# Grouping the score and by-key matmuls into longer interleaved bursts: the schedule in `order()` and the tensor engine's handling of S and ST entries

A Trainium2 kernel in raw Bass, reviewed for correctness before it was run.

## The reference

~~~python
import numpy as np
import jax
import jax.numpy as jnp
def _softmax(x, axis=-1):
    return jax.nn.softmax(x, axis=axis)
def _gelu(x):
    return jax.nn.gelu(x, approximate=True)
def _silu(x):
    return jax.nn.silu(x)
def _sigmoid(x):
    return jax.nn.sigmoid(x)
def _layernorm(x, axis=-1, eps=1e-05):
    m = jnp.mean(x, axis=axis, keepdims=True)
    v = jnp.var(x, axis=axis, keepdims=True)
    return (x - m) / jnp.sqrt(v + eps)
def _scatter_add(tgt, idx, src, axis=0):
    return tgt.at[idx].add(src)
def _segment_sum(src, seg, n):
    return jax.ops.segment_sum(src, seg, n)
kernel_name = 'mk_xattn_ffn_d1_seqx_r8_c8a8ea'
def setup_inputs(seed: int=0):
    np.random.seed(seed)
    _w = jnp.asarray
    def _rec_inputs():
        import jax
        import jax.numpy as jnp
        _rk = jax.random.key(seed)
        x = 7.22e-05 + 1 * jax.random.normal(jax.random.fold_in(_rk, 1), (4, 256, 256), jnp.float32)
        _lenS = 256 - jax.random.randint(jax.random.fold_in(_rk, 7), (4,), 0, max(1, 256 // 4) + 1, jnp.int32)
        _lenS2 = 256 - jax.random.randint(jax.random.fold_in(_rk, 8), (4,), 0, max(1, 256 // 4) + 1, jnp.int32)
        _ctx_1024P = jax.random.normal(jax.random.fold_in(_rk, 11), (4, 16, 128), jnp.float32)
        _ctx_1024c = jax.random.dirichlet(jax.random.fold_in(_rk, 511), 0.3 * jnp.ones((16,), jnp.float32), (4, 256))
        _ctx_1024t = jnp.einsum('bsk,bkd->bsd', _ctx_1024c, _ctx_1024P)
        _ctx_1024t = _ctx_1024t * jax.lax.rsqrt(jnp.mean(jnp.square(_ctx_1024t)) + 1e-12) * 0.953939
        ctx_1024 = -1.39393e-06 + 0.999914 * (_ctx_1024t + 0.3 * jax.random.normal(jax.random.fold_in(_rk, 611), (4, 256, 128), jnp.float32))
        fside_BxSx2_0 = jax.random.uniform(jax.random.fold_in(_rk, 12), (4, 256, 2), jnp.float32, 0.0, 0.999707)
        return (x, ctx_1024, fside_BxSx2_0)
    x, ctx_1024, fside_BxSx2_0 = _rec_inputs()
    def _L0_xattn_setup():
        import jax, jax.numpy as jnp
        import numpy as np
        DIM = 256
        CTX_DIM = 128
        N_HEADS = 32
        HEAD_DIM = DIM // N_HEADS
        POS_DIM = 2
        B, N, CTXN = (2, 256, 256)
        ROPE_BASE = 10000.0
        def apply_axial_rope(x, pos):
            b, n, h, d = x.shape
            p = pos.shape[-1]
            dpa = d // p
            half = dpa // 2
            freqs = ROPE_BASE ** (-jnp.arange(half, dtype=x.dtype) / half)
            ang = pos[..., :, None] * freqs
            cos = jnp.cos(ang)[:, :, None, :, :]
            sin = jnp.sin(ang)[:, :, None, :, :]
            xr = x.reshape(b, n, h, p, half, 2)
            x1, x2 = (xr[..., 0], xr[..., 1])
            out = jnp.stack([x1 * cos - x2 * sin, x1 * sin + x2 * cos], axis=-1)
            return out.reshape(b, n, h, d)
        key = jax.random.key(seed)
        ks = jax.random.split(key, 8)
        x = jax.random.normal(ks[0], (B, N, DIM), jnp.float32)
        ctx = jax.random.normal(ks[1], (B, CTXN, CTX_DIM), jnp.float32)
        pos_map = jax.random.uniform(ks[2], (B, N, POS_DIM), jnp.float32)
        ctx_pos_map = jax.random.uniform(ks[3], (B, CTXN, POS_DIM), jnp.float32)
        Wq = jax.random.normal(ks[4], (DIM, DIM), jnp.float32) / np.sqrt(DIM)
        Wkv = jax.random.normal(ks[5], (CTX_DIM, 2 * DIM), jnp.float32) / np.sqrt(CTX_DIM)
        Wout = jax.random.normal(ks[6], (DIM, DIM), jnp.float32) / np.sqrt(DIM)
        bout = jnp.zeros((DIM,), jnp.float32)
        return {'x': x, 'ctx': ctx, 'pos_map': pos_map, 'ctx_pos_map': ctx_pos_map, 'Wq': Wq, 'Wkv': Wkv, 'Wout': Wout, 'bout': bout}
    _L0_xattn_all = _L0_xattn_setup()
    _L0_xattn_in = {k: v for k, v in _L0_xattn_all.items() if k in ('Wq', 'Wkv', 'Wout', 'bout')}
    del _L0_xattn_all
    def _L0_ffn_setup():
        import jax, jax.numpy as jnp
        import numpy as np
        HID = 256
        INTER = 1024
        NEXP = 8
        TOPK = 2
        EPS = 1e-05
        def _mock_fused_moe(x, selected_experts, routing_weights, expert_weight):
            y = jnp.einsum('bsh,hd->bsd', x, expert_weight)
            scale = routing_weights.sum(axis=-1, keepdims=True)
            return y * scale
        key = jax.random.key(seed)
        ks = jax.random.split(key, 6)
        s = lambda fan_in: 1.0 / np.sqrt(fan_in)
        return {'hidden_states': jax.random.normal(ks[0], (4, 512, HID), dtype=jnp.float32), 'gate_w': jax.random.uniform(ks[1], (HID, NEXP), jnp.float32, -s(HID), s(HID)), 'up_w': jax.random.uniform(ks[2], (HID, INTER), jnp.float32, -s(HID), s(HID)), 'down_w': jax.random.uniform(ks[3], (INTER, HID), jnp.float32, -s(INTER), s(INTER)), 'expert_weight': jax.random.normal(ks[4], (HID, HID), dtype=jnp.float32), 'ln_gamma': jnp.ones((HID,), jnp.float32), 'ln_beta': jnp.zeros((HID,), jnp.float32)}
    _L0_ffn_all = _L0_ffn_setup()
    _L0_ffn_in = {k: v for k, v in _L0_ffn_all.items() if k in ('gate_w', 'up_w', 'down_w', 'expert_weight', 'ln_gamma', 'ln_beta')}
    del _L0_ffn_all
    return {'x': x, 'ctx_1024': ctx_1024, 'fside_BxSx2_0': fside_BxSx2_0, 'L0_xattn_Wq': _L0_xattn_in['Wq'], 'L0_xattn_Wkv': _L0_xattn_in['Wkv'], 'L0_xattn_Wout': _L0_xattn_in['Wout'], 'L0_xattn_bout': _L0_xattn_in['bout'], 'L0_ffn_gate_w': _L0_ffn_in['gate_w'], 'L0_ffn_up_w': _L0_ffn_in['up_w'], 'L0_ffn_down_w': _L0_ffn_in['down_w'], 'L0_ffn_expert_weight': _L0_ffn_in['expert_weight'], 'L0_ffn_ln_gamma': _L0_ffn_in['ln_gamma'], 'L0_ffn_ln_beta': _L0_ffn_in['ln_beta']}
def reference(x, ctx_1024, fside_BxSx2_0, L0_xattn_Wq, L0_xattn_Wkv, L0_xattn_Wout, L0_xattn_bout, L0_ffn_gate_w, L0_ffn_up_w, L0_ffn_down_w, L0_ffn_expert_weight, L0_ffn_ln_gamma, L0_ffn_ln_beta):
    import jax
    import jax.numpy as jnp
    def _L0_xattn_ref(x, ctx, pos_map, ctx_pos_map, Wq, Wkv, Wout, bout):
        import jax, jax.numpy as jnp
        import numpy as np
        DIM = 256
        CTX_DIM = 128
        N_HEADS = 32
        HEAD_DIM = DIM // N_HEADS
        POS_DIM = 2
        B, N, CTXN = (2, 256, 256)
        ROPE_BASE = 10000.0
        def apply_axial_rope(x, pos):
            b, n, h, d = x.shape
            p = pos.shape[-1]
            dpa = d // p
            half = dpa // 2
            freqs = ROPE_BASE ** (-jnp.arange(half, dtype=x.dtype) / half)
            ang = pos[..., :, None] * freqs
            cos = jnp.cos(ang)[:, :, None, :, :]
            sin = jnp.sin(ang)[:, :, None, :, :]
            xr = x.reshape(b, n, h, p, half, 2)
            x1, x2 = (xr[..., 0], xr[..., 1])
            out = jnp.stack([x1 * cos - x2 * sin, x1 * sin + x2 * cos], axis=-1)
            return out.reshape(b, n, h, d)
        b, n, _ = x.shape
        ctx_n = ctx.shape[1]
        q = (x @ Wq).reshape(b, n, N_HEADS, HEAD_DIM)
        k, v = jnp.split(ctx @ Wkv, 2, axis=-1)
        k = k.reshape(b, ctx_n, N_HEADS, HEAD_DIM)
        v = v.reshape(b, ctx_n, N_HEADS, HEAD_DIM)
        q = apply_axial_rope(q, pos_map)
        k = apply_axial_rope(k, ctx_pos_map)
        scale = 1.0 / np.sqrt(HEAD_DIM).astype(np.float32)
        logits = jnp.einsum('bqhd,bkhd->bhqk', q, k) * scale
        w = jax.nn.softmax(logits, axis=-1)
        attn = jnp.einsum('bhqk,bkhd->bqhd', w, v)
        attn = attn.reshape(b, n, N_HEADS * HEAD_DIM)
        return attn @ Wout + bout
    def _L0_ffn_ref(hidden_states, gate_w, up_w, down_w, expert_weight, ln_gamma, ln_beta):
        import jax, jax.numpy as jnp
        import numpy as np
        HID = 256
        INTER = 1024
        NEXP = 8
        TOPK = 2
        EPS = 1e-05
        def _mock_fused_moe(x, selected_experts, routing_weights, expert_weight):
            y = jnp.einsum('bsh,hd->bsd', x, expert_weight)
            scale = routing_weights.sum(axis=-1, keepdims=True)
            return y * scale
        residuals = hidden_states
        logits = jnp.einsum('bsh,he->bse', hidden_states, gate_w)
        routing_weights, selected_experts = jax.lax.top_k(logits, TOPK)
        h = jnp.einsum('bsh,hi->bsi', residuals, up_w)
        h = jnp.square(jax.nn.relu(h))
        shared_out = jnp.einsum('bsi,ih->bsh', h, down_w)
        moe_out = _mock_fused_moe(hidden_states, selected_experts, routing_weights, expert_weight)
        y = shared_out + moe_out
        mu = y.mean(axis=-1, keepdims=True)
        var = jnp.mean(jnp.square(y - mu), axis=-1, keepdims=True)
        return (y - mu) * jax.lax.rsqrt(var + EPS) * ln_gamma + ln_beta
    x = x + _L0_xattn_ref(_layernorm(x, axis=-1), ctx_1024, fside_BxSx2_0, fside_BxSx2_0, L0_xattn_Wq, L0_xattn_Wkv, L0_xattn_Wout, L0_xattn_bout)
    x = x + _L0_ffn_ref(_layernorm(x, axis=-1), L0_ffn_gate_w, L0_ffn_up_w, L0_ffn_down_w, L0_ffn_expert_weight, L0_ffn_ln_gamma, L0_ffn_ln_beta)
    return x
_drawn_inputs = setup_inputs
def setup_inputs(seed=0):
    import zlib
    import numpy as np
    out = dict(_drawn_inputs(seed))
    spreads = {'L0_xattn_bout': (0.0, 0.1), 'L0_ffn_ln_gamma': (1.0, 0.2), 'L0_ffn_ln_beta': (0.0, 0.1)}
    factors = {'L0_ffn_up_w': 4.601, 'L0_ffn_down_w': 4.332}
    for name, (base, spread) in spreads.items():
        noise = np.random.default_rng([zlib.crc32(name.encode()), seed]).standard_normal(out[name].shape)
        drawn = base * np.exp(spread * noise) if base else spread * noise
        out[name] = jnp.asarray(drawn.astype(out[name].dtype))
    for name, factor in factors.items():
        out[name] = (out[name] * factor).astype(out[name].dtype)
    return out
~~~

## The kernel before

This version passed the check below.

Parts that the change does not touch are left out, as marked.

~~~python
import numpy as np
import concourse.bass as bass
from concourse import mybir
from contextlib import ExitStack
BEFORE = {"ln1a": -31, "ln1b": -29, "cT": -27.5, "K": -25.5, "xT": -23, "ks0": -19.5, "Q": -17.5,
          "ks1": -17, "ks2": -15, "V": -10.5, "ks3": -9, "qs0": -7, "qs1": -3.5, "qs2": -2, "qs3": -1.5}
BEFORE_0 = {"ks2": -7, "qs1": 2.5, "qs2": 3.5, "ks3": 5, "qs3": 9, "V": 9}
BEFORE_1 = {"ln1a": -25, "cT": -17, "K": -15.5, "ln1b": -12.5, "xT": -10, "Q": -9.5, "ks0": -9,
            "ks1": -7.5, "ks2": -6, "qs0": -3.5, "ks3": -3.5, "qs1": -2.5, "qs2": -1, "qs3": 1, "V": 3.5}
AFTER = {"o0": 51.5, "o1": 52.5, "aT0": 54.5, "W0": 55.5, "aT1": 56.5, "ln2a0": 58, "W1": 58.5,
         "ln2a1": 61.5, "ln2b0": 62, "ln2b1": 63, "x2T0": 63.5, "x2T1": 64.5, "E0": 65.5, "up0": 67,
         "E1": 67.5, "h0": 68, "up1": 70, "h1": 70.5, "up2": 74, "dn0": 76.5, "up3": 77, "h2": 79.5,
         "dn1": 81, "h3": 83, "dn2": 84, "dn3": 84.5, "ln3a0": 84.5, "ln3a1": 87, "ln3b0": 89.5,
         "ln3b1": 91}
AFTER_1 = {"o0": 51.5, "aT0": 53.5, "o1": 54, "aT1": 57, "W0": 59, "ln2a0": 60, "W1": 60, "ln2b0": 62,
           "ln2a1": 62, "x2T0": 63, "ln2b1": 63, "x2T1": 65, "up0": 67, "h0": 68, "up1": 68.5, "h1": 70,
           "up2": 70, "E0": 71, "dn0": 72.5, "E1": 74, "h2": 74.5, "up3": 74.5, "dn1": 76.5, "h3": 78.5,
           "dn2": 81, "dn3": 81.5, "ln3a0": 82.5, "ln3a1": 86.5, "ln3b0": 88.5, "ln3b1": 93}
LAST = {"o0": 148, "o1": 149, "aT0": 149, "W0": 153.5, "aT1": 154, "ln2a0": 154.5, "W1": 154.5,
        "ln2b0": 159, "ln2a1": 159.5, "x2T0": 160, "ln2b1": 160.5, "E0": 161, "x2T1": 161.5, "up0": 164.5,
        "up1": 164.5, "h0": 165, "E1": 165, "up2": 165.5, "h1": 166, "dn0": 168, "h2": 169, "up3": 170.5,
        "dn1": 171, "h3": 176, "dn2": 176, "dn3": 179.5, "ln3a0": 182, "ln3a1": 187.5, "ln3b0": 192.5,
        "ln3b1": 193.5}
BESIDE_LAST = {"aT0": 53, "W0": 55.5, "aT1": 57, "ln2a0": 58, "W1": 58, "ln2a1": 58, "ln2b0": 58.5,
               "ln2b1": 59.5, "x2T0": 60.5, "x2T1": 60.5, "up0": 63, "h0": 63.5, "E0": 64, "up1": 66,
               "E1": 69, "h1": 69, "dn0": 69, "up2": 70, "dn1": 71.5, "h2": 72, "up3": 73, "h3": 76.5,
               "dn2": 80.5, "dn3": 82, "ln3a0": 84, "ln3a1": 86.5, "ln3b0": 96, "ln3b1": 104.5}
WARM = {"cT": 1, "K": 3, "xT": 1, "Q": 10, "ks0": 15}
WARM_LAST = {"x2T0": 3, "up0": 1}
PIECE_SLOTS = {"up0": 1, "up1": 2, "up2": 6, "up3": 8.5, "out": 12, "down0": 13, "down1": 14.5,
               "down2": 18, "down3": 22.5, "expert": 23}
def order(batches, groups, lag):
    steps, window = batches * groups, 4 * groups
    out = [(w, 0) for w in ("cT", "ln1a", "ln1b", "K", "xT", "Q", "ks0", "ks1")] + [("qs0", 0)]
    background = [(at, w, 0) for w, at in BEFORE_0.items()]
    background += [(window + at, w, 1) for w, at in BEFORE_1.items()]
    background += [(window * b + at, w, b) for b in range(2, batches) for w, at in BEFORE.items()]
    background += [(window * b + at, w, b) for b in range(batches - 3) for w, at in AFTER.items()]
    background += [(window * (batches - 3) + at, w, batches - 3) for w, at in AFTER_1.items()]
    background += [(window * (batches - 2) + BESIDE_LAST.get(w, at), w, batches - 2) for w, at in AFTER.items()]
    background += [(at, w, batches - 1) for w, at in LAST.items()]
    background.sort(key=lambda item: item[0])
    for n in range(steps + lag + 2):
        q = n - lag
        for k in range(4):
            if 0 <= q < steps:
                out.append(("ST", q, k))
            if n < steps:
                out.append(("S", n, k))
            if k == 0 and n % 2 == 0 and 2 <= n <= steps:
                out.append(("MT", n // 2 - 1))
            while background and background[0][0] <= 4 * n + k and background[0][0] < 4 * (steps + lag + 1):
                _, w, b = background.pop(0)
                out.append((w, b))
        if 0 <= q - 1 < steps:
            out.append(("PV", q - 1))
    return out + [(w, b) for _, w, b in background]
def xattn_ffn_kernel(nc, x, ctx_in, pos, Wq, Wkv, Wout, bout, gate_w, up_w, down_w, expert_w,
                     gamma, beta, out):
    f32, f32r = mybir.dt.float32, mybir.dt.float32r
    ALU, ACT, AX = mybir.AluOpType, mybir.ActivationFunctionType, mybir.AxisListType
    P = 128
    B, N, D = x.shape
    CD = ctx_in.shape[2]
    H, HD = 32, 8
    T = N // P
    KC = D // P
    F = up_w.shape[1]
    FT = F // P
    E = gate_w.shape[1]
    HG = 4
    G = H // HG
    Q = P // HG
    EPS = 1e-5
    SCALE = float(1.0 / np.sqrt(np.float32(HD)))
    FREQ1 = float(np.float32(10000.0) ** np.float32(-0.5))
    LAG = 4
    HB = 2
    NS, NST = 2, 2
    UPS = KC * F // 512
    WS = UPS + 2
    MROW = 3 * HD
    ORDER = order(B, G, LAG)
    BANKED = ("cT", "K", "xT", "V", "Q", "ks", "qs", "o", "aT", "W", "x2T", "E", "up", "MT")
    TURN = {}
    for e in ORDER:
        if e[0].rstrip("0123") in BANKED or e[0] in BANKED:
            TURN[e] = len(TURN)
    SPLIT = {e: k for k, e in enumerate(e for e in ORDER if e[0].rstrip("01") in ("cT", "xT", "aT", "x2T"))}
    def by_token_uses(t):
        return [e for e in ORDER if e[0] in ("ln1b", "xT", f"o{t}", f"aT{t}", f"ln2b{t}", f"x2T{t}")]
    for t in range(T):
        uses = by_token_uses(t)
        assert all(w[1] == r[1] and (w[0][:2], r[0][:2]) in (("ln", "xT"), ("o" + str(t), "aT"), ("ln", "x2"))
                   for w, r in zip(uses[::2], uses[1::2])), "uses of the buffer in turn"
    with ExitStack() as stack:
        def sb(name, shape, dt=f32):
            return stack.enter_context(nc.sbuf_tensor(name, shape, dt))
        def bank(name):
            return stack.enter_context(nc.psum_tensor(name, [P, 512], f32))
        def sem(name):
            return stack.enter_context(nc.semaphore(name))
        x_sb = sb("x_sb", [P, B * T, D])
        c_sb = sb("c_sb", [P, 2 * T, CD])
        pos_sb = sb("pos_sb", [P, B * T, 2])
        wq = sb("wq", [P, 2, KC, D], f32r)
        wkv = sb("wkv", [P, 2, 1, 2 * D], f32r)
        wout = sb("wout", [P, 2, KC, D], f32r)
        up = sb("up", [P, 2, KC, F], f32r)
        expert = sb("expert", [P, 2, KC, D + E], f32r)
        down = sb("down", [P, 2, FT, D], f32r)
        bout_sb = sb("bout_sb", [P, D])
        gamma_sb = sb("gamma_sb", [P, D])
        beta_sb = sb("beta_sb", [P, D])
        ident = sb("ident", [P, P])
        neg_half = sb("neg_half", [P, T])
        table_probe = sb("table_probe", [P, T])
        cos8 = sb("cos8", [P, B * T, 8])
        sin8 = sb("sin8", [P, B * T, 8])
        stats = sb("stats", [P, T, 6])
        mv = sb("mv", [P, T, 2])
        var_eps = sb("var_eps", [P, T])
        rstd = sb("rstd", [P, T])
        xn = sb("by_token", [P, T, D])
        xnT = sb("xnT", [P, 2, KC, N], f32r)
        cT = sb("cT", [P, 2, 1, N], f32r)
        rot_c = sb("rot_c", [P, T, D])
        rot_s = sb("rot_s", [P, T, D])
        nat = [sb(f"nat{i}", [P, T, H, Q]) for i in range(2)]
        kstack = [sb(f"kstack{i}", [P, G, N], f32r) for i in range(2)]
        qstack = [sb(f"qstack{i}", [P, G, N], f32r) for i in range(2)]
        vaug = [sb(f"vaug{i}", [P, T, H // 2, 6 * HD]) for i in range(2)]
        mneg = [sb(f"mneg{i}", [P, T, 2, HG]) for i in range(2)]
        mnat = [sb(f"mnat{i}", [P, T, 2, HG * 2]) for i in range(2)]
        mT = [sb(f"mT{i}", [2 * HG * 2, N], f32r) for i in range(2)]
        probs = [sb(f"probs{i}", [P, HG, T, N]) for i in range(2)]
        oT = sb("oT", [P, G // 2, N])
# ... lines 138 to 159 left out
        A = 4 * B * T
# ... lines 161 to 187 left out
        nat_ready = [sem(f"nat_ready{i}") for i in range(2)]
        s_full, s_free, mnat_ready = sem("s_full"), sem("s_free"), sem("mnat_ready")
        m_sent = [sem(f"m_sent{i}") for i in range(2)]
        st_full, st_free, pv_done, oT_ready = sem("st_full"), sem("st_free"), sem("pv_done"), sem("oT_ready")
        route_ready = sem("route_ready")
        hi_ready, raw_hi, raw_lo = sem("hi_ready"), sem("raw_hi"), sem("raw_lo")
# ... lines 194 to 216 left out
        def stack_rows(eng, link, which, b):
# ... lines 218 to 220 left out
            if b >= 1:
                link(rotated)
            else:
                rotated.then_inc(rotated_ready, 1)
                eng.wait_ge(rotated_ready, which + 1)
            if b >= 1:
                eng.wait_ge(bg_full, full(("qs3" if which else "ks3", b - 1)))
            r = rot_c[:].rearrange("p t (h d) -> p (t h) d", d=HD)
            rows = nat[which][:].rearrange("p t h r -> p (t h) r")
            at = lambda k: rows[:, :, k * HD:(k + 1) * HD]
            hi, lo, again = (0, 1, 2) if which else (0, 2, 1)
            link(eng.tensor_scalar(at(hi).bitcast(f32r), r, 1.0, 0.0, ALU.mult, ALU.add))
            if b >= 1:
                eng.tensor_scalar(at(again).bitcast(f32r), r, 1.0, 0.0, ALU.mult, ALU.add)
            eng.tensor_tensor(at(lo).bitcast(f32r), r, at(hi), ALU.subtract).then_inc(nat_ready[which], 1)
        def squares(eng, e, j):
            h = whole[j % HB][:]
# ... lines 238 to 248 left out
        def inner_read(eng, b, j):
            if j >= 2:
                eng.wait_ge(dn_read, 3 * b + j - 1)
            elif b >= 1 and j == 0:
                eng.wait_ge(dn_read, 3 * b)
            elif b >= 1:
                eng.wait_ge(dn_full, b)
        PIECES = [(raw_up[k][:, c * 512:(c + 1) * 512], lambda i, k=k, c=c: up[:, i, k, c * 512:(c + 1) * 512],
# ... lines 257 to 261 left out
        piece_slots = [int(slot) for slot in PIECE_SLOTS.values()]
        assert len(set(piece_slots)) == len(PIECES) and piece_slots == sorted(piece_slots)
        later_loads = [(piece_slots[UPS - 1] + 2, "expert", weights_split, UPS)]
        later_loads += [(piece_slots[UPS + 1 + j - HB] + 2, j, down_split, j - HB + 1) for j in range(HB, FT // 2)]
        later_loads.sort(key=lambda item: item[0])
        def piece_at(e):
            if e[0] == "S" and 4 * e[1] + e[2] in piece_slots:
                return piece_slots.index(4 * e[1] + e[2])
        block = stack.enter_context(nc.Block())
        @block.sync
        def _(sp):
# ... lines 273 to 297 left out
            for v, t in ((bout, bout_sb), (gamma, gamma_sb), (beta, beta_sb)):
                sp.dma_start(t[:], v.rearrange("(a d) -> a d", a=1).broadcast_to((P, D))).then_inc(ld_vec, 16)
            for e in ORDER:
                while later_loads and e[0] == "S" and 4 * e[1] + e[2] >= later_loads[0][0]:
                    _, which, split, count = later_loads.pop(0)
                    sp.wait_ge(split, count)
                    if which == "expert":
                        sp.dma_start(raw_expert[:, :, 0:D], by_rows(expert_w)).then_inc(ld_expert, 16)
                        sp.dma_start(raw_expert[:, :, D:D + E], by_rows(gate_w)).then_inc(ld_expert, 16)
                    else:
                        load_down(which)
                if e[0] == "V" and e[1] + 2 < B:
                    sp.wait_ge(bg_full, full(("cT", e[1])))
                    load_context(e[1] + 2)
                if e[0] == "MT":
                    m = e[1]
                    b, g = step(2 * m)
                    taken(sp, e)
                    sp.wait_ge(s_full, 8 * (m + 1))
                    for s in range(2):
                        for part in range(2):
# ... lines 319 to 328 left out
        def _(pool):
# ... lines 330 to 341 left out
            def inverse_deviation(mean_var, plus_eps, result, ready, done, count):
                pool.wait_ge(ready, count + 1)
                link(pool.tensor_scalar(plus_eps, mean_var[:, :, 1], EPS, None, ALU.add))
                pool.tensor_tensor(result, plus_eps, neg_half[:, 0:result.shape[1]], ALU.pow).then_inc(done, 1)
            for e in ORDER:
                what, b = e[0], e[1]
                if what == "ln1a":
# ... lines 349 to 357 left out
                elif what in ("K", "Q"):
                    which = int(what == "Q")
                    if b >= 1:
                        taken(pool, e)
                        stack_rows(pool, link, which, b)
                    else:
                        pool.wait_ge(rotated_ready, which + 1)
                        rows = nat[which][:].rearrange("p t h r -> p (t h) r")
                        again = 2 if which else 1
                        pool.tensor_scalar(rows[:, :, again * HD:(again + 1) * HD].bitcast(f32r),
                                           rot_c[:].rearrange("p t (h d) -> p (t h) d", d=HD),
# ... lines 369 to 386 left out
                elif what == "x2T1":
                    pool.wait_ge(x2n_ready, T * (b + 1))
                    xv = x_sb[:, b * T:(b + 1) * T, :]
                    pool.tensor_tensor(xv, xv, beta_sb[:].unsqueeze(1).broadcast_to((P, T, D)), ALU.add)\
                        .then_inc(x2b_ready, 1)
                elif piece_at(e) is not None:
                    i = piece_at(e)
                    raw, parts, _, done = PIECES[i]
# ... lines 395 to 409 left out
        def _(act):
# ... lines 411 to 426 left out
            def copy_hi(e, to, of):
                act.wait_ge(bg_full, full(e))
                act.activation(to, of, ACT.Copy).then_inc(hi_ready, 1)
            for e in ORDER:
                what, b = e[0], e[1]
                if piece_at(e) is not None:
                    raw, parts, load, _ = PIECES[piece_at(e)]
                    act.wait_ge(*load)
# ... lines 435 to 456 left out
                elif what[:2] == "ks":
                    j = int(what[2])
                    if b >= 2 and j == 0:
                        act.wait_ge(st_full, HG * G * (b - 1))
                    copy(e, kstack[b % 2][:, 2 * j:2 * j + 2, :], bg(e)[:].rearrange("p (g n) -> p g n", g=2))
                elif what[:2] == "qs":
                    j = int(what[2])
                    if b >= 2 and j == 0:
                        act.wait_ge(st_full, HG * G * (b - 1))
                    copy(e, qstack[b % 2][:, 2 * j:2 * j + 2, :], bg(e)[:].rearrange("p (g n) -> p g n", g=2))
                    if e == ("qs0", 0):
                        act.activation(table_probe[:], neg_half[:], ACT.Exp)
                elif what == "MT":
# ... lines 470 to 472 left out
                    copy(e, mT[m % 2][:], bg(e)[0:4 * HG, 0:N])
                elif what == "ST":
                    n, i = e[1], e[2]
                    k = HG * n + i
                    act.wait_ge(st_full, k + 1)
                    if i == 0 and n >= 2:
                        act.wait_ge(pv_done, n - 1)
                    elif i == 0:
# ... lines 481 to 484 left out
                elif what == "PV":
                    n = e[1]
                    b, g = step(n)
                    if g % 2:
                        act.wait_ge(pv_done, n + 1)
                        if g == 1 and b >= 1:
                            bg_read(act, ("o1", b - 1))
                        elif g == 1:
# ... lines 493 to 504 left out
                elif what[0] == "E":
# ... lines 506 to 508 left out
                    if b >= 1:
                        act.wait_ge(y_ready, T * (b - 1) + t + 1)
                    else:
                        act.wait_ge(weights_split, WS)
                    emptied(act.activation(moe[:, t, :], bg(e)[:, 0:D], ACT.Copy, scale=route[:, t:t + 1]), e)
                elif what[:2] == "up":
                    j = int(what[2])
                    act.wait_ge(bg_full, full(e))
                    if 4 * b + j >= HB:
                        act.wait_ge(h_ready, 4 * b + j - HB + 1)
                    else:
                        act.wait_ge(down_split, FT // 2)
                    emptied(act.activation(whole[j % HB][:],
# ... lines 522 to 529 left out
        def _(dve):
# ... lines 531 to 547 left out
            def angles_in_turns():
# ... lines 549 to 551 left out
                dve.tensor_copy(by_frequency[:, :, :, 0], pos_sb[:])
                link(dve.tensor_scalar(by_frequency[:, :, :, 1], pos_sb[:], FREQ1, None, ALU.mult))
                two_pi = 2 * np.pi
                magic = 1.5 * 2.0 ** 23
                link(dve.tensor_scalar(turns, a, float(1 / two_pi), magic, ALU.mult, ALU.add))
                link(dve.tensor_scalar(turns, turns, magic, None, ALU.subtract))
            def rotary_angles():
                a = ang
# ... lines 560 to 567 left out
                dve.tensor_scalar(arg[:, 0, :], a, pi, -pi, ALU.min, ALU.max)
                link(dve.tensor_scalar(turns, a, float(np.pi / 2), None, ALU.add))
                link(dve.tensor_scalar(wrap, turns, pi, -two_pi, ALU.is_gt, ALU.mult))
                link(dve.tensor_tensor(turns, turns, wrap, ALU.add))
                dve.tensor_scalar(arg[:, 1, :], turns, pi, -pi, ALU.min, ALU.max).then_inc(arg_ready, 1)
            def rotary_tables():
# ... lines 574 to 576 left out
                dve.tensor_copy(pairs(sin8)[:, :, 0], trig[:, 0, :])
                dve.tensor_scalar(pairs(sin8)[:, :, 1], trig[:, 0, :], -1.0, None, ALU.mult).then_inc(tables_ready, 1)
                dve.wait_ge(tables_ready, 1)
            def rotate(e, which, b):
# ... lines 581 to 597 left out
            def lo_part(e, parts, tokens=slice(0, N)):
# ... lines 599 to 601 left out
                emptied(dve.tensor_tensor(lo, of, hi.bitcast(f32), ALU.subtract), e)
            for e in ORDER:
                what, b = e[0], e[1]
                if what == "cT":
                    if b >= 1:
                        dve.wait_ge(bg_full, full(("V", b - 1)))
                    else:
                        angles_in_turns()
                    lo_part(e, cT)
# ... lines 611 to 648 left out
                elif what == "S":
                    n, k = e[1], e[2]
                    m = n // 2
                    if k == 0 and n % 2 == 0 and m >= 2:
                        dve.wait_ge(mnat_ready, m - 1)
                        dve.wait_ge(bg_full, full(("MT", m - 2)))
                    dve.wait_ge(s_full, 4 * n + k + 1)
                    dve.tensor_reduce(mneg[m % 2][:, :, n % 2, s_head(k)],
                                      ps_s[(4 * n + k) % NS][:].rearrange("p (t k) -> p t k", t=T),
                                      AX.X, ALU.max, negate=True).then_inc(s_free, 1)
                    if n % 2 and k == 3:
                        dve.wait_ge(s_free, 4 * (n + 1))
                        of = mneg[m % 2][:].rearrange("p t s i -> p t (s i)")
# ... lines 662 to 700 left out
                elif what[0] == "E":
# ... lines 702 to 706 left out
                    dve.tensor_tensor(route[:, t:t + 1], top8[:, t, 0:1], top8[:, t, 1:2], ALU.add)\
                        .then_inc(route_ready, 1)
                elif what[:2] == "up" and b == B - 1:
                    squares(dve, e, int(what[2]))
                elif what[0] == "h" and b == B - 1:
                    lo_squares(dve, b, int(what[1]))
                elif what[:4] == "ln3a":
# ... lines 714 to 717 left out
                    if b >= 1:
                        dve.wait_ge(fin_ready, T * (b - 1) + t + 1)
                    else:
                        dve.wait_ge(weights_split, WS)
                    dve.tensor_tensor(y[:, t, :], ps_dn[:, t * D:(t + 1) * D], moe[:, t, :], ALU.add).then_inc(y_ready, 1)
                    dve.wait_ge(y_ready, T * b + t + 1)
                    if b >= 1:
                        dve.wait_ge(rstd3_ready, T * (b - 1) + t + 1)
                    mean_variance(y[:, tile, :], stats3[:, tile, :], mv3[:, tile, :], mv3_ready)
                    dve.wait_ge(mv3_ready, T * b + t + 1)
                    dve.scalar_tensor_tensor(out=y[:, t, :], in0=y[:, t, :], scalar=mv3[:, t, 0:1], in1=gamma_sb[:],
                                             op0=ALU.subtract, op1=ALU.mult).then_inc(yn_ready, 1)
                elif what[:4] == "ln3b":
                    t = int(what[4])
                    dve.wait_ge(yn_ready, T * b + t + 1)
                    dve.wait_ge(rstd3_ready, T * b + t + 1)
                    dve.wait_ge(x2b_ready, b + 1)
                    if b >= 1:
                        dve.wait_ge(out_done[t], 16 * b)
                    dve.scalar_tensor_tensor(out=fin[:, t, :], in0=y[:, t, :], scalar=rstd3[:, t:t + 1],
                                             in1=x_sb[:, b * T + t, :], op0=ALU.mult, op1=ALU.add).then_inc(fin_ready, 1)
        @block.tensor
        def _(pe):
            def begin(e):
                k = TURN[e]
                if k >= 2:
                    pe.wait_ge(bg_free[k % 2], k // 2)
            def transposes(e, blocks):
                begin(e)
                at = 0
                for block_ in blocks:
                    m = block_.shape[0]
                    ins = pe.transpose(bg(e)[0:block_.shape[1], at:at + m], block_, ident[:])
                    at += m
                ins.then_inc(bg_full, 1)
            def split_product(to, lhs, rhs, fresh):
                of, in_rhs = fresh
                early, late = (((0, 0), (1, 0)), (0, 1)) if in_rhs else (((0, 0), (0, 1)), (1, 0))
                terms = [(k, a, b_) for k in range(len(lhs)) for a, b_ in early]
                terms += [(k, *late) for k in range(len(lhs))]
                for c, (k, a, b_) in enumerate(terms):
                    if c == 0:
                        pe.wait_ge(hi_ready, SPLIT[of] + 1)
                    if (a, b_) == late and k == 0:
                        taken(pe, of)
                    ins = pe.matmul(to, lhs[k][a], rhs[k][b_], start=(c == 0), stop=(c == len(terms) - 1))
                return ins
            def split_by_token(e, lhs, rhs, kc, cols, fresh):
                begin(e)
                for t in range(T):
                    ins = split_product(bg(e)[:, t * D:(t + 1) * D],
                                        [[lhs[:, a, k, t * P:(t + 1) * P] for a in range(2)] for k in range(kc)],
                                        [[rhs[:, a, k, cols] for a in range(2)] for k in range(kc)], (fresh, False))
                ins.then_inc(bg_full, 1)
            def keep_warm(count):
                for _ in range(count):
                    pe.transpose(ps_st[NST - 1][:, 0:P], ident[:], ident[:])
            def scores_wait(e):
                n, k = e[1], e[2]
                b, g = step(n)
                if g % 2 == 0 and k == 0:
                    taken(pe, (f"ks{g // 2}", b))
                    taken(pe, (f"qs{g // 2}", b))
                if 4 * n + k >= NS:
                    pe.wait_ge(s_free, 4 * n + k - NS + 1)
            def scores(e, t):
                n, k = e[1], e[2]
                b, g = step(n)
                rows = head_rows(s_head(k))
                return pe.matmul(ps_s[(4 * n + k) % NS][:, t * N:(t + 1) * N],
                                 qstack[b % 2][rows, g, t * P:(t + 1) * P], kstack[b % 2][rows, g, :],
                                 start=(t == 0), stop=(t == T - 1))
            def by_key_wait(e):
                n, i = e[1], e[2]
                if i == 0 and n % 2 == 0:
                    pe.wait_ge(m_sent[n // 2 % 2], 64 * (n // 4 + 1))
                if HG * n + i >= NST:
                    pe.wait_ge(st_free, HG * n + i - NST + 1)
            def by_key(e, t):
                n, i = e[1], e[2]
                b, g = step(n)
                rows = head_rows(i)
                return pe.matmul(ps_st[(HG * n + i) % NST][:, t * N:(t + 1) * N],
                                 kstack[b % 2][rows, g, t * P:(t + 1) * P], qstack[b % 2][rows, g, :],
                                 start=(t == 0), stop=(t == T - 1))
            pe.wait_ge(ident_ready, 1)
            for at, e in enumerate(ORDER):
                what, b = e[0], e[1]
                beside = what == "S" and at > 0 and ORDER[at - 1][0] == "ST"
                if b == 0 and what in WARM:
                    keep_warm(WARM[what])
                if b == B - 1 and what in WARM_LAST:
                    keep_warm(WARM_LAST[what])
                if what == "cT":
                    pe.wait_ge(ld_c[b], 16)
                    transposes(e, [c_sb[:, b % 2 * T + t, :] for t in range(T)])
                elif what == "K":
                    if b == 0:
                        pe.wait_ge(raw_lo, 1)
                    split_by_token(e, cT, wkv, 1, slice(0, D), ("cT", b))
                elif what == "V":
                    split_by_token(e, cT, wkv, 1, slice(D, 2 * D), ("cT", b))
                elif what == "xT":
                    pe.wait_ge(xn_ready, b + 1)
                    transposes(e, [xn[:, t, k * P:(k + 1) * P] for k in range(KC) for t in range(T)])
                elif what == "Q":
                    if b == 0:
                        pe.wait_ge(raw_lo, 2)
                    split_by_token(e, xnT, wq, KC, slice(0, D), ("xT", b))
                elif what[:2] in ("ks", "qs"):
                    which, j = int(what[0] == "q"), int(what[2])
                    if b == 0 and j == 0:
                        pe.wait_ge(nat_const, 3)
                    if j == 0:
                        pe.wait_ge(nat_ready[which], b + 1)
                        if b == 0:
                            pe.wait_ge(second_hi, which + 1)
                    rows = nat[which][:].rearrange("p t (g i) r -> p t g (i r)", g=G)
                    transposes(e, [rows[:, t, g, :] for g in (2 * j, 2 * j + 1) for t in range(T)])
                elif beside:
                    pass
                elif what == "S":
                    scores_wait(e)
                    for t in range(T):
                        ins = scores(e, t)
                    ins.then_inc(s_full, 1)
                elif what == "MT":
                    m = e[1]
                    pe.wait_ge(mnat_ready, m + 1)
                    transposes(e, [mnat[m % 2][:, t, :, :].rearrange("p a i -> p (a i)") for t in range(T)])
                elif what == "ST":
                    pair = ORDER[at + 1] if ORDER[at + 1][0] == "S" else None
                    by_key_wait(e)
                    if pair:
                        scores_wait(pair)
                    for t in range(T):
                        last = by_key(e, t)
                        if t == T - 1:
                            last.then_inc(st_full, 1)
                        if pair:
                            ins = scores(pair, t)
                    if pair:
                        ins.then_inc(s_full, 1)
                elif what == "PV":
                    n = e[1]
                    b, g = step(n)
                    pe.wait_ge(st_free, HG * (n + 1))
                    if n >= 2 and n % 2 == 0:
                        pe.wait_ge(oT_ready, n // 2)
                    if g == 0:
                        taken(pe, ("V", b))
                    odd = n % 2 == 1
                    for t in range(T):
                        for i in range(HG):
                            ins = pe.matmul(ps_o[Q * i:Q * (i + 1), 0:N],
                                            vaug[b % 2][:, t, HG * (g // 2) + i, 2 * HD * odd:2 * HD * odd + Q],
                                            probs[n % 2][:, i, t, :],
                                            start=(not odd and t == 0), stop=(odd and t == T - 1))
                    ins.then_inc(pv_done, 1)
                elif what[0] == "o":
                    t = int(what[1])
                    pe.wait_ge(oT_ready, G // 2 * (b + 1))
                    transposes(e, [oT[:, m, t * P:(t + 1) * P] for m in range(G // 2)])
                elif what[:2] == "aT":
                    t = int(what[2])
                    taken(pe, (f"o{t}", b))
                    rows = attn.rearrange("p t h d -> p t (h d)")
                    transposes(e, [rows[:, t, k * P:(k + 1) * P] for k in range(KC)])
                elif what[0] == "W":
                    t = int(what[1])
                    if b == 0:
                        pe.wait_ge(weights_split, WS)
                    begin(e)
                    split_product(bg(e)[:, 0:D],
                                  [[attnT[:, a, k, t * P:(t + 1) * P] for a in range(2)] for k in range(KC)],
                                  [[wout[:, a, k, :] for a in range(2)] for k in range(KC)],
                                  ((f"aT{t}", b), False)).then_inc(bg_full, 1)
                elif what[:3] == "x2T":
                    t = int(what[3])
                    pe.wait_ge(x2n_ready, T * b + t + 1)
                    transposes(e, [x2n[:, t, k * P:(k + 1) * P] for k in range(KC)])
                elif what[0] == "E":
                    t = int(what[1])
                    begin(e)
                    split_product(bg(e)[:, 0:D + E],
                                  [[x2nT[:, a, k, t * P:(t + 1) * P] for a in range(2)] for k in range(KC)],
                                  [[expert[:, a, k, :] for a in range(2)] for k in range(KC)],
                                  ((f"x2T{t}", b), False)).then_inc(bg_full, 1)
                elif what[:2] == "up":
                    j = int(what[2])
                    begin(e)
                    for f in range(2):
                        tile = slice((2 * j + f) * P, (2 * j + f + 1) * P)
                        ins = split_product(bg(e)[:, f * N:(f + 1) * N],
                                            [[up[:, a, k, tile] for a in range(2)] for k in range(KC)],
                                            [[x2nT[:, a, k, :] for a in range(2)] for k in range(KC)],
                                            (("x2T1", b), True))
                    ins.then_inc(bg_full, 1)
                elif what[:2] == "dn":
                    j = int(what[2])
                    pe.wait_ge(h_ready, 4 * b + j + 1)
                    if b == 0 and j == 0:
                        pe.wait_ge(down_split, 4)
                    if b >= 1 and j == 0:
                        pe.wait_ge(y_ready, T * b)
                    for t in range(T):
                        terms = [(f, a, c) for f in range(2) for a, c in ((0, 0), (0, 1), (1, 0))]
                        for i, (f, a, c) in enumerate(terms):
                            ins = pe.matmul(ps_dn[:, t * D:(t + 1) * D], inner[:, j % 2, a, f, t * P:(t + 1) * P],
                                            down[:, c, 2 * j + f, :],
                                            start=(j == 0 and t == 0 and i == 0),
                                            stop=(j == 3 and t == T - 1 and i == len(terms) - 1))
                    ins.then_inc(dn_full if j == 3 else dn_read, 1)
_INS = ["x", "ctx_1024", "fside_BxSx2_0", "L0_xattn_Wq", "L0_xattn_Wkv", "L0_xattn_Wout", "L0_xattn_bout",
        "L0_ffn_gate_w", "L0_ffn_up_w", "L0_ffn_down_w", "L0_ffn_expert_weight", "L0_ffn_ln_gamma",
        "L0_ffn_ln_beta"]
def kernel(**inputs):
    import numpy as _np
    import concourse.bacc as _bacc
    from concourse import mybir as _mybir
    from concourse.bass_utils import run_bass_kernel_spmd as _run
    nc = _bacc.Bacc("TRN2", target_bir_lowering=False, num_devices=1)
    arrays, args = {}, []
    for name in _INS:
        a = _np.ascontiguousarray(inputs[name])
        arrays[f"in_{name}"] = a
        args.append(nc.dram_tensor(f"in_{name}", a.shape, _mybir.dt.from_np(a.dtype), kind="ExternalInput").ap())
    result = nc.dram_tensor("result", inputs["x"].shape, _mybir.dt.float32, kind="ExternalOutput").ap()
# ... lines 946 to 949 left out
~~~

## The change

The schedule now emits scores in twos, so that `ST`, `S`, `ST`, `S` stand next to each other, with transposes and background work placed after each such group instead of after every head. The tensor engine collects neighbouring `S` and `ST` entries into one burst and issues all their first-token products, then all their second-token products. Successive matmuls therefore use different row groups of the array and different PSUM banks and can overlap. Each product keeps its own wait and its own `s_full` or `st_full` increment.

~~~diff
--- before.py
+++ after.py
@@ -41,16 +41,17 @@
     background += [(at, w, batches - 1) for w, at in LAST.items()]
     background.sort(key=lambda item: item[0])
     for n in range(steps + lag + 2):
         q = n - lag
-        for k in range(4):
-            if 0 <= q < steps:
-                out.append(("ST", q, k))
-            if n < steps:
-                out.append(("S", n, k))
+        for k in (0, 2):
+            for half in (k, k + 1):
+                if 0 <= q < steps:
+                    out.append(("ST", q, half))
+                if n < steps:
+                    out.append(("S", n, half))
             if k == 0 and n % 2 == 0 and 2 <= n <= steps:
                 out.append(("MT", n // 2 - 1))
-            while background and background[0][0] <= 4 * n + k and background[0][0] < 4 * (steps + lag + 1):
+            while background and background[0][0] <= 4 * n + k + 1 and background[0][0] < 4 * (steps + lag + 1):
                 _, w, b = background.pop(0)
                 out.append((w, b))
         if 0 <= q - 1 < steps:
             out.append(("PV", q - 1))
@@ -800,11 +801,25 @@
                 return pe.matmul(ps_st[(HG * n + i) % NST][:, t * N:(t + 1) * N],
                                  kstack[b % 2][rows, g, t * P:(t + 1) * P], qstack[b % 2][rows, g, :],
                                  start=(t == 0), stop=(t == T - 1))
             pe.wait_ge(ident_ready, 1)
+            in_rows = {"S": (scores_wait, scores, s_full), "ST": (by_key_wait, by_key, st_full)}
             for at, e in enumerate(ORDER):
                 what, b = e[0], e[1]
-                beside = what == "S" and at > 0 and ORDER[at - 1][0] == "ST"
+                if what in in_rows:
+                    if at and ORDER[at - 1][0] in in_rows:
+                        continue
+                    burst = [e]
+                    while ORDER[at + len(burst)][0] in in_rows:
+                        burst.append(ORDER[at + len(burst)])
+                    for t in range(T):
+                        for u in burst:
+                            wait, product, signal = in_rows[u[0]]
+                            if t == 0:
+                                wait(u)
+                            ins = product(u, t)
+                            if t == T - 1:
+                                ins.then_inc(signal, 1)
                 if b == 0 and what in WARM:
                     keep_warm(WARM[what])
                 if b == B - 1 and what in WARM_LAST:
                     keep_warm(WARM_LAST[what])
@@ -833,32 +848,12 @@
                         if b == 0:
                             pe.wait_ge(second_hi, which + 1)
                     rows = nat[which][:].rearrange("p t (g i) r -> p t g (i r)", g=G)
                     transposes(e, [rows[:, t, g, :] for g in (2 * j, 2 * j + 1) for t in range(T)])
-                elif beside:
-                    pass
-                elif what == "S":
-                    scores_wait(e)
-                    for t in range(T):
-                        ins = scores(e, t)
-                    ins.then_inc(s_full, 1)
                 elif what == "MT":
                     m = e[1]
                     pe.wait_ge(mnat_ready, m + 1)
                     transposes(e, [mnat[m % 2][:, t, :, :].rearrange("p a i -> p (a i)") for t in range(T)])
-                elif what == "ST":
-                    pair = ORDER[at + 1] if ORDER[at + 1][0] == "S" else None
-                    by_key_wait(e)
-                    if pair:
-                        scores_wait(pair)
-                    for t in range(T):
-                        last = by_key(e, t)
-                        if t == T - 1:
-                            last.then_inc(st_full, 1)
-                        if pair:
-                            ins = scores(pair, t)
-                    if pair:
-                        ins.then_inc(s_full, 1)
                 elif what == "PV":
                     n = e[1]
                     b, g = step(n)
                     pe.wait_ge(st_free, HG * (n + 1))
~~~

## The check

The check is the build for the chip, then a run in the instruction-level simulator with its race detector on. The run must end, and the outputs must be finite and agree with the reference within bounds. The ways it can end:

A. it passes
B. a data race: two accesses to the same memory (SBUF, PSUM or DRAM) that nothing orders, a PSUM bank conflict among them
C. a semaphore race: a wait that different increments can meet, or an increment or clear that is not ordered with a wait and can change what the wait sees
D. deadlock or hang: instructions wait on each other for ever, whether the build finds the cycle, the simulator stops, or the run times out
E. NaN or inf turns up in an output or on the way
F. wrong values: finite, but they differ from the reference by more than the check allows
G. a read of memory that was never written or still holds another tile's data, or an access out of bounds
H. the build refuses the kernel: no space, an operand or instruction that the hardware rules do not allow, or a check of the builder such as low-precision accumulation
I. the chip stops the program with an error

## The review, before the run

**Bank reuse inside a burst (highest risk).** `ps_s` and `ps_st` have two banks each (`NS, NST = 2, 2`). `scores_wait` asks for `s_free >= 4n + k - NS + 1`. `s_free` rises only when the vector engine's `tensor_reduce` has read the bank, and that reduce waits for `s_full >= 4n + k + 1`.

In the new loop every wait of the burst runs in the `t == 0` pass. Every `ins.then_inc(signal, 1)` runs in the `t == T - 1` pass. A burst is therefore safe only if it holds at most two `S` and two `ST`. The code does not cap it: `while ORDER[at + len(burst)][0] in in_rows` runs until some other entry appears.

**Does another entry always stand between groups?** With `G = 8`, `window` is 32. After the k=0 group the separators are `MT` (even n, 2 to 32) or background up to 4n+1. After the k=2 group they are background up to 4n+3, or `PV` once n ≥ 5. The early background keys are:
- batch 0: ks2 -7, qs1 2.5, qs2 3.5, ks3 5, qs3 9, V 9;
- batch 1 (32 + `BEFORE_1`): ln1a 7, cT 15, K 16.5, ln1b 19.5.

Trip by trip:
- n=0: ks2, then qs1. Separated.
- n=1: qs2 and ks3, then ln1a. Separated.
- n=2, k=0: MT(0), qs3, V. Separated.
- n=2, k=2: the limit is 11, the next key is 15, and there is no PV. Nothing is emitted.
- n=3, k=0: the limit is 13, n is odd so there is no MT. Nothing is emitted.
- n=3, k=2: the limit is 15, so cT(1) ends the run.

The burst is therefore S(2,2), S(2,3), S(3,0), S(3,1), S(3,2), S(3,3), six score products over two banks.

**Working that burst out.** The products have indices 10 to 15, and `s_full` stands at 10.
- In the `t == 0` pass, index 10 waits for `s_free >= 9` and index 11 for `>= 10`. Both are met.
- Index 12, S(3,0), waits for `s_free >= 11`, which needs the reduce of index 10.
- That reduce waits for `s_full >= 11`, whose increment lies in the `t == 1` pass, behind the blocked wait in the same in-order stream.

The tensor and vector engines wait on each other. Nothing else increments either semaphore. The old code issued an unpaired `S` complete with both tokens before the next wait, so it could not reach this state.

A second run of the same kind follows at n=4 and 5. After K(1) at 16.5 no key is ≤ 19 and PV has not begun, so ST(0,2) through S(5,1) form eight entries.

**Later gaps.** From n=5, PV closes every trip. Odd n from 5 to 31 each find a key in (4n-1, 4n+1], for example 19.5, 28.5, 35.5, 44.5 and 51.5. The `ST`-only trips n=33, 34 and 35 find 133, 135.5 and 140.5. Those bursts have at most two products per bank pair.

**PSUM accumulation.** As the Trainium skill's PSUM page says, a starting matmul clears the written-bits of its bank on the quadrants it writes. In a burst of at most four, open groups lie in four separate banks, and `start=(t == 0)` with `stop=(t == T - 1)` still holds for each. Safe.

**Operand waits.** `taken` for `ks`/`qs` is still called at k=0 of even g, before the products that need it. The background order is unchanged, so `by_token_uses` and its assertion still hold. Safe.

**Control flow.** `continue` skips entries already issued in a burst. The burst head falls through to branches that match neither `S` nor `ST`. The final entries are PV and background, so the `while` does not run past the list. Safe.

**Shapes, dtypes, numerics.** The operands and products are unchanged.

The place that deserves the least trust is the uncapped burst together with the empty background interval between keys 9 and 15.

A 2%, B 1%, C 1%, D 94%, E 0%, F 1%, G 0%, H 1%, I 0%.

Forecast: D

## The result

The version deadlocked.

~~~text
DeadlockException: Deadlock detected!
simulate(): machine quiescent with 35 timeline(s) still parked — deadlock:
  core 0 I-1227: parked on SemWait { wait: SyncWait { sync_type: semaphore, id: 138, ant_name: Some("s_full"), wait_mode: sem_ge_imm, wait_value: Some(11), wait_reg: None }, receive_overhead_ns: 7 }
  core 0 I-1229: parked on DeviceAcquire { device: Engine { engine: DVE, component: WAIT_STAGE }, role: OTHER, parts: DeviceParts { mask: 65535, mode: 0 } }
  core 0 I-1231: parked on DeviceAcquire { device: Engine { engine: DVE, component: WAIT_STAGE }, role: OTHER, parts: DeviceParts { mask: 65535, mode: 0 } }
  core 0 I-1233: parked on DeviceAcquire { device: Engine { engine: DVE, component: WAIT_STAGE }, role: OTHER, parts: DeviceParts { mask: 65535, mode: 0 } }
  core 0 I-1235: parked on DeviceAcquire { device: Engine { engine: DVE, component: WAIT_STAGE }, role: OTHER, parts: DeviceParts { mask: 65535, mode: 0 } }
  core 0 I-1237: parked on DeviceAcquire { device: Engine { engine: DVE, component: WAIT_STAGE }, role: OTHER, parts: DeviceParts { mask: 65535, mode: 0 } }
  core 0 I-1239: parked on DeviceAcquire { device: Engine { engine: DVE, component: WAIT_STAGE }, role: OTHER, parts: DeviceParts { mask: 65535, mode: 0 } }
  core 0 I-1241: parked on DeviceAcquire { device: Engine { engine: DVE, component: WAIT_STAGE }, role: OTHER, parts: DeviceParts { mask: 65535, mode: 0 } }
  core 0 I-1243: parked on DeviceAcquire { device: Engine { engine: DVE, component: WAIT_STAGE }, role: OTHER, parts: DeviceParts { mask: 65535, mode: 0 } }
  core 0 I-2167: parked on DeviceAcquire { device: Engine { engine: PE, component: WAIT_STAGE }, role: OTHER, parts: DeviceParts { mask: 65535, mode: 0 } }
  core 0 I-2167: parked on SemWait { wait: SyncWait { sync_type: semaphore, id: 139, ant_name: Some("s_free"), wait_mode: sem_ge_imm, wait_value: Some(11), wait_reg: None }, receive_overhead_ns: 29 }
  core 0 I-2169: parked on DeviceAcquire { device: Engine { engine: PE, component: WAIT_STAGE }, role: OTHER, parts: DeviceParts { mask: 65535, mode: 0 } }
  core 0 I-2171: parked on DeviceAcquire { device: Engine { engine: PE, component: WAIT_STAGE }, role: OTHER, parts: DeviceParts { mask: 65535, mode: 0 } }
  core 0 I-2173: parked on DeviceAcquire { device: Engine { engine: PE, component: WAIT_STAGE }, role: OTHER, parts: DeviceParts { mask: 65535, mode: 0 } }
  core 0 I-2174: parked on DeviceAcquire { device: Engine { engine: PE, component: WAIT_STAGE }, role: OTHER, parts: DeviceParts { mask: 65535, mode: 0 } }
[cut]
~~~

## The repair

A later version passed the same check. Against the failing version:

~~~diff
--- before.py
+++ after.py
@@ -797,26 +797,28 @@
             def by_key(e, t):
                 n, i = e[1], e[2]
                 b, g = step(n)
                 rows = head_rows(i)
                 return pe.matmul(ps_st[(HG * n + i) % NST][:, t * N:(t + 1) * N],
                                  kstack[b % 2][rows, g, t * P:(t + 1) * P], qstack[b % 2][rows, g, :],
                                  start=(t == 0), stop=(t == T - 1))
             pe.wait_ge(ident_ready, 1)
             in_rows = {"S": (scores_wait, scores, s_full), "ST": (by_key_wait, by_key, st_full)}
-            for at, e in enumerate(ORDER):
+            bursts = {}
+            for e in ORDER:
+                if e[0] in in_rows:
+                    bursts.setdefault((e[1] + LAG * (e[0] == "ST"), e[2] // 2), []).append(e)
+            for e in ORDER:
                 what, b = e[0], e[1]
                 if what in in_rows:
-                    if at and ORDER[at - 1][0] in in_rows:
+                    burst = bursts[e[1] + LAG * (what == "ST"), e[2] // 2]
+                    if e != burst[0]:
                         continue
-                    burst = [e]
-                    while ORDER[at + len(burst)][0] in in_rows:
-                        burst.append(ORDER[at + len(burst)])
                     for t in range(T):
                         for u in burst:
                             wait, product, signal = in_rows[u[0]]
                             if t == 0:
                                 wait(u)
                             ins = product(u, t)
                             if t == T - 1:
                                 ins.then_inc(signal, 1)
                 if b == 0 and what in WARM:
~~~

## Why

**The fault.** A burst of any length meets two score banks. The burst is gathered by `while ORDER[at + len(burst)][0] in in_rows:`, which stops only at an entry that is neither `S` nor `ST`. All waits then run in the first pass (`if t == 0: wait(u)`), and all increments in the second (`if t == T - 1: ins.then_inc(signal, 1)`). With `NS, NST = 2, 2`, a third score product in a burst waits for a bank whose first user has not yet signalled.

**Where a third product appears.** `order()` does not guarantee a separator after each group.
- After the k=2 group of n=2 the background limit is 11.
- After the k=0 group of n=3 the limit is 13, and n is odd, so there is no `MT`.
- Keys up to 9 are already emitted, and the next is 15 (`cT` of batch 1, 32 - 17).
- `PV` begins only at n=5.

So S(2,2), S(2,3), S(3,0), S(3,1), S(3,2), S(3,3) stand together, products 10 to 15, and `cT` ends the run.

**How the message comes about.** In code order the tensor stream has these steps:
1. Product 10 waits for `s_free >= 9` and issues its first-token matmul.
2. Product 11 waits for `s_free >= 10` and issues its first-token matmul.
3. Product 12, S(3,0), waits for `4n + k - NS + 1` = 11.
4. Only in the second pass does product 10 raise `s_full` from 10 to 11.

The vector stream has `dve.wait_ge(s_full, 4 * n + k + 1)`, which is 11 for S(2,2), and then the `tensor_reduce` that raises `s_free` to 11.

Step 3 waits for that reduce. The reduce waits for step 4, which lies behind step 3 in the same in-order stream. The log shows both ends: a wait on `s_full` with `wait_value: Some(11)`, and I-2167 on `s_free` with `wait_value: Some(11)`. In the code shown, the sync engine waits on `s_full` only in multiples of 8, and the vector engine waits on `s_free` only in multiples of 4. The two values 11 therefore belong to this pair. The other printed lines are parked on the wait stage of the vector or the tensor engine, I-2167 once more among them.

**The repair.** `bursts.setdefault((e[1] + LAG * (e[0] == "ST"), e[2] // 2), []).append(e)` keys entries by trip and half. Adding `LAG` puts ST(n - 4) into trip n. A burst then holds at most two `S` and two `ST`, even where nothing separates groups in `ORDER`. From the third on, score product i waits for the reduce of product i - 2, whose signal belongs to an earlier burst.

`burst = bursts[...]` and `if e != burst[0]` select the group and skip its other members. Together they replace the `while` and the test on `ORDER[at - 1]`. This is a cure: the cycle is gone, and no wait was weakened. Replacing `enumerate` only drops an index that nothing uses any more. The repair hunk leaves `order()`, the two wait helpers and the pass structure untouched.

**Not settled.** By the same count, ST(0,2) to S(5,1) forms an eight-entry burst at n=4 and 5. ST(1,0) would wait for `st_free >= 3` before product 2 signals `st_full`. The run stopped earlier, so that one was not run. The log is cut and prints no semaphore values; `s_full` = 10 is inferred from the code.

## On a chip

It would hang a chip too: the cycle lies in the program's own semaphore waits on in-order streams, and nothing shown raises either semaphore by another route. The Trainium skill's page on debugging hangs lists an unsatisfiable set of semaphore waits as a kernel-level cause, which ends in an execution timeout; no chip run is shown.

## The review in hindsight

The review was right, and it named the pair of waits that the tool later printed. The deciding step was to treat the burst's length as a property of the generated schedule and to list the background keys trip by trip: "n=2, k=2: the limit is 11, the next key is 15, and there is no PV. Nothing is emitted." That gave the six-product run.

Placing each wait in its pass then showed index 12 waiting for `s_free >= 11` ahead of the increment that takes `s_full` to 11. Both numbers stand in the log.

The review also reported a second long run at n=4 and 5. The simulator stopped before it, so that part stays a reading of the code. No step in the review is contradicted by the run or by the repair.

## What to carry to other kernels

When a change moves all waits of a group ahead of all its signals, the group may hold no more users of a buffer set than there are buffers, so find the line that caps its size. If the size comes from neighbours in a generated list, generate the list by hand over the first trips, where fillers may be missing, and look for a gap. Key the group by what bounds it, such as trip and half, so that adjacency in the schedule cannot make it longer.
